# Two attention layers, a pooled feed-forward block and a mixture of experts

A Trainium2 kernel in raw Bass, and a series of changes to it. Each change is traced through the code, then its result is given.

The kernel runs two attention layers with an output stage each, a feed-forward block between them and a mixture of experts at the end, over B = 4 batches of S = 512 tokens. In `attention`, Tensor computes a maximum pass (`score_max`) two windows ahead of the transposed scores (`score_t`), Activation exponentiates into the ring `M.Pr`, and `product` accumulates in PSUM bank 6, with bank 7 copied out as the sums in layer 0. Banks 0 to 3 are shared by numbered uses (maxima, turns, projection pieces), which Tensor announces on `sm_ready` and Vector releases on `sm_free`. SP moves the stacked operands `Qs` and `Ks`, the maximum row and the sums by DMA. Inside a block, explicit semaphores order the engines against each other, with thresholds computed from the loop register inside `Fori`.

## The inputs

The reference program's inputs, by name, type and shape:

~~~text
L0_attn_x: float32 [4, 512, 128]
L0_attn_Wq: float32 [128, 512]
L0_attn_Wkv: float32 [128, 1024]
L0_attn_Wout: float32 [512, 128]
L0_attn_lambda_q1: float32 [32]
L0_attn_lambda_k1: float32 [32]
L0_attn_lambda_q2: float32 [32]
L0_attn_lambda_k2: float32 [32]
L0_attn_gamma: float32 [64]
L0_ffn_input_patterns: float32 [1024, 128]
L0_ffn_process_input_weights: float32 [512, 1024]
L0_ffn_process_values: float32 [512, 64]
L0_ffn_output_input_weights: float32 [1024, 64]
L0_ffn_output_patterns: float32 [1024, 128]
L1_attn_W_in: float32 [128, 384]
L1_attn_b_in: float32 [384]
L1_attn_W_out: float32 [128, 128]
L1_attn_b_out: float32 [128]
L1_attn_gamma: float32 [128]
L1_attn_beta: float32 [128]
L1_ffn_router_w: float32 [8, 128]
L1_ffn_w_fc: float32 [8, 512, 128]
L1_ffn_w_proj: float32 [8, 128, 512]
L1_ffn_shared_fc: float32 [512, 128]
L1_ffn_shared_proj: float32 [128, 512]
~~~

## The kernel

This version passes the check below. Parts that the changes do not touch are left out, as marked.

~~~python
from contextlib import ExitStack
import math
import numpy as np
import concourse.bass as bass
from concourse import mybir
F32 = mybir.dt.float32
F16 = mybir.dt.float16
ALU = mybir.AluOpType
ACT = mybir.ActivationFunctionType
AX = mybir.AxisListType
P = 128
D = 128
B = 4
S = 512
T = B * S
NT = T // P
TPB = S // P
BANK = 512
NQK = 16
H0, DH0, DV0 = 8, 32, 64
DH1 = 8
RD = DH1 // 2
LAMBDA_INIT = 0.8 - 0.6 * math.exp(-0.3)
SROWS = 96
PRING = 16
N_IN, N_PROC, N_OUT, D_PV = 1024, 512, 1024, 64
K_IN, K_PROC, K_OUT = N_IN // 8, N_PROC // 8, N_OUT // 8
NE, FF = 8, 512
NX = NE + 1
WSCALE = 64.0
MSHIFT = -3.0e38
EPS_LN, EPS_RMS = 1e-5, 1e-8
class Links:
    def __init__(self, eng, sem, base=0):
        self.eng, self.sem, self.base, self.n = eng, sem, base, 0
# ... lines 36 to 39 left out
class AttnPlan:
# ... lines 41 to 67 left out
    def before(self, w, last):
        return w * self.per_window + (0 if last else sum(1 for p in self.pieces if p[0] < w))
    def use(self, w, s, kind, i=0, last=False):
        n = self.before(w, last)
        for step in range(4):
            for pair in range(self.J // 2):
                if kind == "sm" and (step, pair) == (s, i):
                    return n
                n += 1
            if not last and (w, step) in self.pieces:
                if kind == "piece" and step == s:
                    return n
                n += 1
        assert kind == "tr"
        return n
def attention(nc, M, plan):
    A, L, J, W = plan, plan.layer, plan.J, plan.W
    PS = M.PS
    ctx = ExitStack()
    def sem(name):
        return ctx.enter_context(nc.semaphore(f"l{L}_{name}"))
    with ctx:
        weights_in = sem("weights_in")
        xb_in = sem("xb_in")
        stack_in = [sem(f"stack_in{g}") for g in range(W)]
        bounce_out = sem("bounce_out")
        max_in = [sem(f"max_in{p}") for p in range(2)]
        sums_out = [sem(f"sums_out{p}") for p in range(2)]
        sm_ready = sem("sm_ready")
        sm_free = sem("sm_free")
        st_ready = sem("st_ready")
        exp_done = sem("exp_done")
        pv_done = sem("pv_done")
        o_evac = sem("o_evac")
        hi_done = sem("hi_done")
        v_copied = sem("v_copied")
        own = sem("own")
        pool_own = sem("pool_own")
        carried = sem("carried")
        ready = sem("ready")
        block = ctx.enter_context(nc.Block())
        piece_order = list(A.pieces.values())
        @block.sync
        def _(sp):
            M.load_weights(sp, L, weights_in)
            def wait(s, value):
                sp.wait_ge(s, value)
                if not isinstance(value, int):
                    sp.sem_inc(carried, 1)
            def load_xb(b):
                if L == 0:
                    sp.dma_start(M.xb[:], M.xT_dram[:, bass.ds(b * S, S)]).then_inc(xb_in, 16)
                else:
                    sp.dma_start(M.xb[:], M.xT[:, bass.ds(b * S, S)]).then_inc(xb_in, 16)
            def load_stack(g):
                blocks = [(M.Qs, 0, 0), (M.Qs, 1, 0), (M.Qs, 2, 1), (M.Ks, 0, 2), (M.Ks, 1, 3), (M.Ks, 2, 2)]
                for stack, blk, part in blocks:
                    if L == 0:
                        hp, half = g // 2, g % 2
                        for j in range(J):
                            row = DH0 * (2 * j + half)
                            sp.dma_start(stack[DH0 * blk:DH0 * (blk + 1), g * J + j, :],
                                         M.qk[row:row + DH0, part, hp, :]).then_inc(stack_in[g], 16)
                    else:
                        src = M.qk_dram[part, g * J * DH1:(g + 1) * J * DH1, :]
                        sp.dma_start(stack[DH1 * blk:DH1 * (blk + 1), g * J:(g + 1) * J, :],
                                     src.rearrange("(h p) t -> p h t", p=DH1)).then_inc(stack_in[g], 16)
            def bounce(n):
                sp.dma_start(M.qk_dram.rearrange("k p t -> p k t"), M.qk[:, :, 0, :]).then_inc(bounce_out, 16)
                wait(bounce_out, 16 * (n + 1))
            def max_row(u, g, par):
                wait(sm_free, u + 1)
                sp.dma_start(M.Qs[SROWS:SROWS + 1, g * J:(g + 1) * J, :], M.mrow[par][0:4 * J, :])\
                  .then_inc(max_in[par], 16)
            load_xb(0)
            sp.wait_ge(ready, 1)
            sp.wait_ge(sm_free, A.NP)
            if L == 1:
                bounce(0)
            for g in range(W):
                load_stack(g)
            for g in range(2):
                max_row(A.NP + (g + 1) * A.per_window - 1, g, g % 2)
            def batch(b, last):
                base, stb = A.U0 + b * A.UB, 4 * J * W * b
                if not last:
                    wait(sm_free, base - 1)
                    load_xb(b + 1)
                for w in range(W):
                    if not last and w in A.loads:
                        if L == 1 and w == 1:
                            wait(sm_free, base + A.use(1, 2, "piece") + 1)
                            for g in range(W):
                                wait(stack_in[g], 16 * A.nd * (b + 1))
                            bounce(b + 1)
                        for g in A.loads[w]:
                            if L == 0:
                                wait(sm_free, base + A.use(1 if g < 4 else 5, 2, "piece") + 1)
                            wait(st_ready, stb + 4 * J * (g + 1))
                            load_stack(g)
                    if not (last and w >= W - 2):
                        max_row(base + A.use(w, 0, "tr", last=last), (w + 2) % W, w % 2)
                    if L == 0:
                        wait(o_evac, A.ecnt * (W * b + w + 1))
                        sp.dma_start(M.sums_dram[bass.ds(b, 1), w].rearrange("a t q -> (a t) q"),
                                     M.sums[w % 2][0:P:32, :]).then_inc(sums_out[w % 2], 16)
            with sp.Fori(0, B - 1) as b:
                batch(b, False)
            batch(B - 1, True)
            if L == 0:
                for par in range(2):
                    sp.wait_ge(sums_out[par], 16 * B * W // 2)
        @block.gpsimd
        def _(pool):
            if L == 0:
                nc.gpsimd.memset(M.ones[:], 1.0).then_inc(pool_own, 1)
                pool.wait_ge(pool_own, 1)
                nc.gpsimd.memset(M.Ks[SROWS:SROWS + 1], 1.0).then_inc(ready, 1)
            else:
                nc.gpsimd.memset(M.Qs[0:SROWS], 0.0).then_inc(pool_own, 1)
                pool.wait_ge(pool_own, 1)
                nc.gpsimd.memset(M.Ks[0:SROWS], 0.0).then_inc(ready, 1)
                pool.wait_ge(weights_in, 16 * M.n_weights[L])
                nc.gpsimd.tensor_tensor(M.x[:], M.x[:], M.x[:], ALU.add).then_inc(pool_own, 1)
                pool.wait_ge(pool_own, 2)
                nc.gpsimd.tensor_tensor(M.x[:], M.x[:], M.bo[:].rearrange("p (o d) -> p o d", o=1).broadcast_to([P, NT, D]),
                                        ALU.add)
        @block.tensor
        def _(pe):
            pe.sem_inc(pv_done, A.credit)
            pe.wait_ge(weights_in, M.n_weights[L] * 16)
            pe.wait_ge(ready, 1)
            def free(base, local):
                u = base + local
                if not (isinstance(u, int) and u < 2):
                    pe.wait_ge(sm_free, u - 1)
                return 2 * (local % 2)
            def score_max(base, local, g, qt, pair):
                bank = free(base, local)
# ... lines 207 to 211 left out
            def turn_max(base, local):
                pe.wait_ge(sm_free, base + local)
                bank = 2 * (local % 2)
                pe.transpose(PS[0:4 * J, bank, 0:P], M.negm[:, 0:4 * J], M.ident[:]).then_inc(sm_ready, 1)
            def piece(base, local, name, nb):
                pe.wait_ge(xb_in, 16 * (nb + 1))
                bank = free(base, local)
                if L == 0:
                    for i in range(2):
                        c = 2 * int(name[1]) + i
                        if name[0] == "v":
                            mm = pe.matmul(PS[:, bank + i, :], M.xb[:, c * P:(c + 1) * P], M.Wkv[:, 512:1024],
                                           start=True, stop=True)
                        else:
                            w_ = (M.Wq if name[0] == "q" else M.Wkv)[:, c * P:(c + 1) * P]
                            mm = pe.matmul(PS[:, bank + i, :], w_, M.xb[:], start=True, stop=True)
                elif name in ("q", "k"):
                    c = 0 if name == "q" else 1
                    pe.matmul(PS[:, bank, :], M.Win[:, c * D:(c + 1) * D], M.xb[:], start=True, stop=True)
                    mm = pe.matmul(PS[:, bank + 1, :], M.WinR[:, c * D:(c + 1) * D], M.xb[:], start=True, stop=True)
                else:
                    for i in range(2):
                        c = 2 * int(name[1]) + i
                        mm = pe.matmul(PS[:, bank + i, 0:D], M.xb[:, c * P:(c + 1) * P], M.Win[:, 2 * D:3 * D],
                                       start=True, stop=True)
                mm.then_inc(sm_ready, 1)
            def score_t(k, b):
                w, kt = k // 4, k % 4
                for j in range(J):
                    n, slot = k * J + j, w * J + j
                    nb = 4 * W * J * b + n
                    if not (isinstance(nb, int) and nb < 2):
                        pe.wait_ge(exp_done, nb - 1)
                    if j == 0 and kt == 0:
                        pe.wait_ge(max_in[w % 2], 16 * (W // 2 * b + w // 2 + 1))
                    pe.matmul(PS[:, 4 + n % 2, :], M.Ks[0:SROWS + 1, slot, kt * P:(kt + 1) * P],
                              M.Qs[0:SROWS + 1, slot, :], start=True, stop=True).then_inc(st_ready, 1)
            def product(k, b):
                w, kt = k // 4, k % 4
                if kt == 0:
                    pe.wait_ge(o_evac, A.ecnt * (W * b + w))
                    if w in (0, A.last_v):
                        pe.wait_ge(v_copied, 3 + 4 * b + (1 if w else 0))
                pe.wait_ge(exp_done, 4 * W * J * b + J * (k + 1))
                for j in range(J):
                    slot = (k * J + j) % PRING
                    if L == 0:
                        hp = w // 2
                        mm = pe.matmul(PS[64 * j:64 * j + 64, 6, :],
                                       M.V[:, kt, hp * P + DV0 * j:hp * P + DV0 * (j + 1)], M.Pr[:, slot, :],
                                       start=(kt == 0), stop=(kt == 3), skip_group_check=True)
                    else:
                        h = w * J + j
                        mm = pe.matmul(PS[32 * j:32 * j + 32, 6, :], M.V[:, kt, 32 * h:32 * h + 32], M.Pr[:, slot, :],
# ... lines 266 to 273 left out
            for i, name in enumerate(piece_order):
                piece(0, i, name, 0)
            for g in range(2):
                pe.wait_ge(stack_in[g], 16 * A.nd)
                for qt in range(4):
                    for pair in range(J // 2):
# ... lines 280 to 282 left out
            def batch(b, last):
                base = A.U0 + b * A.UB
                for k in range(4 * W):
                    w, s = k // 4, k % 4
                    if not (last and w >= W - 2):
                        g = (w + 2) % W
                        if s == 0:
                            pe.wait_ge(stack_in[g], 16 * A.nd * (b + (2 if w + 2 >= W else 1)))
                        for pair in range(J // 2):
                            score_max(base, A.use(w, s, "sm", pair, last), g, s, pair)
                    if not (last and k == 4 * W - 1):
                        score_t((k + 1) % (4 * W), b if k < 4 * W - 1 else b + 1)
                    if not last and (w, s) in A.pieces:
                        piece(base, A.use(w, s, "piece"), A.pieces[(w, s)], b + 1)
                    product(k, b)
                    if s == 3 and not (last and w >= W - 2):
                        turn_max(base, A.use(w, 0, "tr", last=last))
            with pe.Fori(0, B - 1) as b:
                batch(b, False)
            batch(B - 1, True)
        @block.scalar
        def _(act):
            def exps(k, b):
                for j in range(J):
                    n = k * J + j
                    nb = 4 * W * J * b + n
                    act.wait_ge(st_ready, nb + 1)
                    if j == 0:
                        act.wait_ge(pv_done, 4 * W * b + k + 1)
                    nc.scalar.activation(M.Pr[:, n % PRING, :], PS[:, 4 + n % 2, :], ACT.Exp, scale=A.scale)\
                      .then_inc(exp_done, 1)
            def high_parts(base, local, name):
                u = base + local
                bank = 2 * (local % 2)
                act.wait_ge(sm_ready, u + 1)
                c = 2 * int(name[1])
                part = 0 if name[0] == "q" else 2
                nc.scalar.activation(M.qk[:, part, c:c + 2, :], PS[:, bank:bank + 2, :], ACT.Copy).then_inc(hi_done, 1)
            if L == 0:
                for i, name in enumerate(piece_order):
                    if name[0] in "qk":
                        high_parts(0, i, name)
            exps(0, 0)
            def batch(b, last):
                base = A.U0 + b * A.UB
                for k in range(4 * W):
                    w, s = k // 4, k % 4
                    if k < 4 * W - 1:
                        exps(k + 1, b)
                    elif not last:
                        exps(0, b + 1)
                    if L == 0 and not last and (w, s) in A.pieces and A.pieces[(w, s)][0] in "qk":
                        name = A.pieces[(w, s)]
                        for g in range(4 * int(name[1]), 4 * int(name[1]) + 4):
                            act.wait_ge(stack_in[g], 16 * A.nd * (b + 1))
                        high_parts(base, A.use(w, s, "piece"), name)
                    if s == 3:
                        act.wait_ge(pv_done, A.credit + 4 * W * b + k + 1)
                        if L == 0:
                            nc.scalar.activation(M.o[:, w % 2, w // 2, bass.ds(b * S, S)], PS[:, 6, :], ACT.Copy)\
                              .then_inc(o_evac, 1)
                            act.wait_ge(sums_out[w % 2], 16 * (W // 2 * b + w // 2))
                            nc.scalar.activation(M.sums[w % 2][:], PS[:, 7, :], ACT.Copy).then_inc(o_evac, 1)
                        else:
                            nc.scalar.activation(M.o[:, w, bass.ds(b * S, S)], PS[:, 6, :], ACT.Copy)\
                              .then_inc(o_evac, 1)
            with act.Fori(0, B - 1) as b:
                batch(b, False)
            batch(B - 1, True)
        @block.vector
        def _(dve):
            def reduce(base, local, qt, pair):
                bank = 2 * (local % 2)
                dve.wait_ge(sm_ready, base + local + 1)
                cols = M.negm[:, 8 * pair:8 * pair + 8].rearrange("p (j q) -> p j q", q=4)[:, :, qt]
                nc.vector.tensor_reduce(cols, PS[:, bank:bank + 2, :], AX.X, ALU.max, negate=True).then_inc(sm_free, 1)
            def take_row(base, local, par, count):
                bank = 2 * (local % 2)
                dve.wait_ge(sm_ready, base + local + 1)
                dve.wait_ge(max_in[par], 16 * count)
                nc.vector.tensor_copy(M.mrow[par][0:4 * J, :], PS[0:4 * J, bank, 0:P]).then_inc(sm_free, 1)
            def piece(base, local, name, hi_count, own_base, b1):
                bank = 2 * (local % 2)
                u = base + local
                dve.wait_ge(sm_ready, u + 1)
                if L == 0 and name[0] == "v":
                    c = 2 * int(name[1])
                    nc.vector.tensor_copy(M.Vn[:, c:c + 2, :], PS[:, bank:bank + 2, :]).then_inc(sm_free, 1)
                elif L == 0:
                    c, part = 2 * int(name[1]), 0 if name[0] == "q" else 2
                    dve.wait_ge(hi_done, hi_count)
                    nc.vector.tensor_tensor(M.qk[:, part + 1, c:c + 2, :], PS[:, bank:bank + 2, :],
                                            M.qk[:, part, c:c + 2, :], ALU.subtract).then_inc(sm_free, 1)
                elif name[0] == "v":
                    for i in range(2):
                        c = 2 * int(name[1]) + i
                        dst = M.Vn[:, c, :].rearrange("p (h e) -> p h e", e=32)[:, :, 0:DH1]
                        last = nc.vector.tensor_tensor(dst, PS[:, bank + i, 0:D].rearrange("p (h e) -> p h e", e=DH1),
                                                       M.bv[:].rearrange("p (h e) -> p h e", e=DH1), ALU.add)
                    last.then_inc(sm_free, 1)
                else:
                    c, part = (0, 0) if name == "q" else (1, 2)
                    link = Links(dve, own, own_base)
                    dve.wait_ge(sm_free, u)
                    link(nc.vector.scalar_tensor_tensor(out=M.rot[:, 0, :], in0=PS[:, bank, :], scalar=M.bqk[:, c:c + 1],
                                                        in1=M.cos[:], op0=ALU.add, op1=ALU.mult))
# ... lines 389 to 391 left out
                    link(nc.vector.tensor_tensor(M.rot[:, 0, :], M.rot[:, 0, :], M.rot[:, 1, :], ALU.add))
                    dve.wait_ge(bounce_out, 16 * b1)
                    link(nc.vector.tensor_copy(M.qk[:, part, 0, :], M.rot[:, 0, :]))
                    nc.vector.tensor_tensor(M.qk[:, part + 1, 0, :], M.rot[:, 0, :], M.qk[:, part, 0, :],
                                            ALU.subtract).then_inc(sm_free, 1)
            def copy_v(region):
                cols = slice(region * P, (region + 1) * P)
# ... lines 399 to 406 left out
            for i, name in enumerate(piece_order):
                if name[0] in "qk":
                    hi0 += 1
                piece(0, i, name, hi0, own0 + 4 * i, 0)
            dve.wait_ge(sm_free, A.NP)
            for region in range(3):
                copy_v(region)
# ... lines 414 to 418 left out
            def batch(b, last):
                base = A.U0 + b * A.UB
                hi, ni = 0, 0
                for w in range(W):
                    for s in range(4):
                        if not (last and w >= W - 2):
                            for pair in range(J // 2):
                                reduce(base, A.use(w, s, "sm", pair, last), s, pair)
                        if s == 2 and w in A.vcopies and not (last and w > 1):
                            dve.wait_ge(pv_done, A.credit + 4 * W * b + A.vcopies[w][1])
                            if w > 1:
                                vl = max(p for p in A.pieces if A.pieces[p][0] == "v")
                                dve.wait_ge(sm_free, base + A.use(*vl, "piece") + 1)
                            for region in A.vregions[w]:
                                copy_v(region)
                        if not last and (w, s) in A.pieces:
                            name = A.pieces[(w, s)]
                            if name[0] in "qk":
                                hi += 1
                            piece(base, A.use(w, s, "piece"), name, hi0 + b * hi0 + hi, own0 + 8 * (b + 1) + 4 * ni, b + 1)
                            ni += 1
                    if not (last and w >= W - 2):
                        take_row(base, A.use(w, 0, "tr", last=last), w % 2, W // 2 * b + w // 2 + 1)
# ... lines 442 to 447 left out
def l0_output(nc, M):
    PS = M.PS
    HP = H0 // 2
    ctx = ExitStack()
    def sem(name):
        return ctx.enter_context(nc.semaphore(f"out0_{name}"))
# ... lines 454 to 457 left out
    with ctx:
# ... lines 459 to 527 left out
        def _(dve):
# ... lines 529 to 542 left out
            for b in range(B):
# ... lines 544 to 546 left out
                link(nc.vector.scalar_tensor_tensor(out=o[:, 1], in0=o[:, 1], scalar=M.nlam[:, 0:1],
                                                    in1=rsum[b % 2][:, :, 1, :], op0=ALU.mult, op1=ALU.mult))
                nc.vector.tensor_tensor(o[:, 0], o[:, 0], o[:, 1], ALU.add).then_inc(diff, 1)
            dve.wait_ge(rms, 1)
            link(nc.vector.tensor_scalar(M.crms[:], M.crms[:], EPS_RMS, None, ALU.add))
# ... lines 552 to 565 left out
        def _(act):
            act.wait_ge(own, 2)
            nc.scalar.activation(M.lams[:, 2:4], M.lams[:, 0:2], ACT.Exp).then_inc(lam_e, 1)
            for b in range(B):
                act.wait_ge(diff, b + 1)
                if b >= 2:
                    act.wait_ge(ms, b - 1)
                nc.scalar.activation(sqb[b % 2], M.o[:, 0, :, b * S:(b + 1) * S], ACT.Square).then_inc(sq, 1)
                act.wait_ge(ms, b + 1)
                if b >= 2:
                    act.wait_ge(ms_out, 32 * b)
                nc.scalar.activation(M.msb[b % 2][:], PS[:, b % 2, :], ACT.Copy).then_inc(ms_c, 1)
            act.wait_ge(ms_in, 16)
            nc.scalar.activation(M.crms[:], M.cms[:], ACT.Sqrt).then_inc(rms, 1)
            def take_yT(b):
                act.wait_ge(yT, b + 1)
                if b >= 2:
                    act.wait_ge(y, b - 1)
                nc.scalar.activation(M.yT[b % 2][:], PS[:, b % 2, :], ACT.Copy).then_inc(yT_c, 1)
            take_yT(0)
            for b in range(B):
                if b + 1 < B:
                    take_yT(b + 1)
                act.wait_ge(var, b + 1)
                nc.scalar.activation(M.std[:, 0:TPB], M.mv[:, 0:TPB, 1], ACT.Sqrt, bias=M.eps[:, 0:1]).then_inc(std, 1)
                act.wait_ge(x1T, b + 1)
                nc.scalar.activation(M.xT[:, b * S:(b + 1) * S], PS[:, 4 + b % 2, :], ACT.Copy).then_inc(x1T_c, 1)
# ... lines 593 to 630 left out
    def src(t):
        return M.x[:, first + t, :]
# ... lines 633 to 647 left out
def ffn(nc, M):
    PS = M.PS
    NTI, NTP, NTO = N_IN // P, N_PROC // P, N_OUT // P
    ctx = ExitStack()
    def sem(name):
        return ctx.enter_context(nc.semaphore(f"ffn_{name}"))
    with ctx:
# ... lines 655 to 728 left out
        def _(act):
            for b in range(B):
                for n in range(NTI):
                    i = b * NTI + n
                    act.wait_ge(acts, i + 1)
                    if i >= 2:
                        act.wait_ge(gelu, i - 1)
                    nc.scalar.activation(M.junk[i % 2][:], PS[:, i % 4, :], ACT.Gelu, accum_out=M.actsum[:, n, b:b + 1])\
                      .then_inc(gelu, 1)
            def take_cols(nt, count):
                act.wait_ge(repT, count)
                nc.scalar.activation(M.colb[:, 0:nt * B], PS[:, 6, 0:nt * B], ACT.Copy).then_inc(repT_c, 1)
            take_cols(NTI, 1)
            act.wait_ge(lin, 1)
            nc.scalar.activation(M.rowa[:, 0:N_PROC], PS[0:B, 0, :], ACT.Gelu).then_inc(lin_g, 1)
            act.wait_ge(pmax, 1)
            nc.scalar.activation(M.rowb[:, 0:N_PROC], M.rowa[:, 0:N_PROC], ACT.Exp, bias=M.tops[:, 8:9]).then_inc(pexp, 1)
            take_cols(NTP, 2)
            act.wait_ge(agg, 1)
            nc.scalar.activation(M.aggT[:], PS[0:D_PV, 7, 0:B], ACT.Copy).then_inc(agg_c, 1)
            act.wait_ge(lin, 2)
            nc.scalar.activation(M.rowa[:], PS[0:B, 1:3, :].rearrange("p a b -> p (a b)"), ACT.Gelu).then_inc(lin_g, 1)
            take_cols(NTO, 3)
            act.wait_ge(res, 1)
            nc.scalar.activation(M.res[:], PS[0:B, 3, 0:D], ACT.Copy).then_inc(res_c, 1)
            for i in range(2 * B):
                act.wait_ge(var, i + 1)
                nc.scalar.activation(M.std[:, 0:TPB], M.mv[:, 0:TPB, 1], ACT.Sqrt, bias=M.eps[:, 0:1]).then_inc(std, 1)
        @block.vector
        def _(dve):
# ... lines 759 to 775 left out
            def negate_max():
                nc.vector.tensor_scalar(M.tops[:, 8:9], M.tops[:, 0:1], -1.0, None, ALU.mult).then_inc(pmax, 1)
# ... lines 778 to 791 left out
            def take_xnT(b):
                dve.wait_ge(xnT, b + 1)
                nc.vector.tensor_scalar(M.xT[:, b * S:(b + 1) * S], PS[:, 4 + b % 2, :], M.gb1[:, 0:1], M.gb1[:, 1:2],
                                        ALU.mult, ALU.add).then_inc(xnT_c, 1)
            for b in range(B):
                x = M.x[:, TPB * b:TPB * (b + 1), :]
# ... lines 798 to 806 left out
def l1_output(nc, M):
    PS = M.PS
    ctx = ExitStack()
    def sem(name):
        return ctx.enter_context(nc.semaphore(f"out1_{name}"))
    with ctx:
# ... lines 813 to 870 left out
        def _(act):
            def take_x3T(b):
                act.wait_ge(x3T, b + 1)
                nc.scalar.activation(M.xT[:, b * S:(b + 1) * S], PS[:, 6, :], ACT.Copy).then_inc(x3T_c, 1)
                nc.scalar.activation(M.xTh[:, b * S:(b + 1) * S], PS[:, 6, :], ACT.Copy).then_inc(x3T_h, 1)
            nc.scalar.activation(M.fch[:], M.fc[:], ACT.Copy, scale=WSCALE).then_inc(wh, 1)
            nc.scalar.activation(M.prh[:], M.pr[:], ACT.Copy, scale=WSCALE).then_inc(wh, 1)
            for t in range(NT):
                act.wait_ge(cxT, t + 1)
                if t >= 2:
                    act.wait_ge(y, t - 1)
                nc.scalar.activation(M.cxT[t % 2][:], PS[:, 2 + t % 2, 0:P], ACT.Copy).then_inc(cxT_c, 1)
                if t % TPB == TPB - 1:
                    act.wait_ge(var, t // TPB + 1)
                    nc.scalar.activation(M.std[:, 0:TPB], M.mv[:, 0:TPB, 1], ACT.Sqrt, bias=M.eps[:, 0:1]).then_inc(std, 1)
                    if t > TPB:
                        take_x3T(t // TPB - 1)
            take_x3T(B - 1)
            act.wait_ge(lsub, 1)
            nc.scalar.activation(M.rt[:, 0], M.rt[:, 0], ACT.Exp).then_inc(lexp, 1)
        @block.vector
        def _(dve):
# ... lines 893 to 897 left out
            for t in range(NT):
# ... lines 899 to 903 left out
                dve.wait_ge(y, t + 1)
                nc.vector.tensor_tensor(M.x[:, t, :], M.x[:, t, :], PS[:, 4 + t % 2, 0:D], ALU.add).then_inc(y_added, 1)
                if t % TPB == TPB - 1:
                    b = t // TPB
# ... lines 908 to 922 left out
            dve.wait_ge(lexp, 1)
            link(nc.vector.tensor_reduce(two, prob, AX.X, ALU.add))
            link(nc.vector.reciprocal(three, two))
            link(nc.vector.tensor_tensor(prob, prob, spread(three, NE), ALU.mult))
# ... lines 927 to 931 left out
            link(nc.vector.tensor_tensor(M.eq[:], M.eq[:], tri, ALU.mult))
            link(nc.vector.tensor_tensor(M.gt[:], M.gt[:], M.eq[:], ALU.add))
            link(nc.vector.tensor_reduce(M.rt[:, 1], M.gt[:], AX.X, ALU.add))
            link(nc.vector.scalar_tensor_tensor(out=M.rt[:, 1], in0=M.rt[:, 1], scalar=1.5, in1=prob,
                                                op0=ALU.is_lt, op1=ALU.mult))
            link(nc.vector.tensor_reduce(one, M.rt[:, 1], AX.X, ALU.add))
            link(nc.vector.tensor_scalar(one, one, 1e-9, None, ALU.max))
            link(nc.vector.reciprocal(two, one))
# ... lines 940 to 942 left out
def moe(nc, M):
    PS = M.PS
    NF = FF // P
    U = NX * NF
    HB, OB = 3, 3
    ctx = ExitStack()
    def sem(name):
        return ctx.enter_context(nc.semaphore(f"moe_{name}"))
    with ctx:
        h_ready = sem("h_ready")
        h_free = sem("h_free")
        sq_done = sem("sq_done")
        hi_done = sem("hi_done")
        lo_done = sem("lo_done")
        p_done = sem("p_done")
        o_free = sem("o_free")
        own = sem("own")
        var = sem("var")
        std = sem("std")
        carried = sem("carried")
        y_ready = sem("y_ready")
        y_out = sem("y_out")
        block = ctx.enter_context(nc.Block())
        NL = 1 + 1 + 1
        @block.tensor
        def _(pe):
            pe.sem_inc(p_done, 2)
            def hidden(u, g):
                e, f = u // NF, u % NF
                pe.wait_ge(h_free, U * g + u + 1)
                cols = slice(e * FF + f * P, e * FF + (f + 1) * P)
                xh, xl = M.xTh[:, bass.ds(g * S, S)], M.xTl[:, bass.ds(g * S, S)]
                out = PS[:, u % HB, :]
                pe.matmul(out, M.fch[:, cols], xh, start=True, stop=False)
                pe.matmul(out, M.fch[:, cols], xl, start=False, stop=False)
                pe.matmul(out, M.fcl[:, cols], xh, start=False, stop=True).then_inc(h_ready, 1)
            def project(u, g):
                e, f = u // NF, u % NF
                if f == 0:
                    pe.wait_ge(o_free, NX * g + e + 1)
                pe.wait_ge(lo_done, 2 + U * g + u + 1)
                hh, hl = M.hh[u % 2], M.hl[u % 2]
                for t in range(TPB):
                    out = PS[:, 4 + e % OB, t * D:(t + 1) * D]
                    cols = slice(t * P, (t + 1) * P)
                    w = (e * NF + f) * D
                    pe.matmul(out, hh[:, cols], M.prh[:, w:w + D], start=(f == 0 and t == 0), stop=False,
                              skip_group_check=True)
                    pe.matmul(out, hh[:, cols], M.prl[:, w:w + D], start=False, stop=False, skip_group_check=True)
                    mm = pe.matmul(out, hl[:, cols], M.prh[:, w:w + D], start=False, stop=(f == NF - 1 and t == TPB - 1),
                                   skip_group_check=True)
                mm.then_inc(p_done, 1)
            with pe.Fori(0, B) as g:
                hidden(0, g)
                hidden(1, g)
                for u in range(U):
                    if u + 2 < U:
                        hidden(u + 2, g)
                    project(u, g)
        @block.scalar
        def _(act):
            act.sem_inc(h_free, HB)
            with act.Fori(0, B) as g:
                for u in range(U):
                    n = U * g + u
                    act.wait_ge(h_ready, n + 1)
                    act.wait_ge(sq_done, n + 1)
                    nc.scalar.activation(M.r[u % 2][:], PS[:, u % HB, :], ACT.Relu, scale=1.0 / WSCALE).then_inc(h_free, 1)
                    act.wait_ge(h_free, HB + n + 1)
                    act.wait_ge(p_done, n + 1)
                    nc.scalar.activation(M.hh[u % 2][:], M.r[u % 2][:], ACT.Square).then_inc(hi_done, 1)
                act.wait_ge(var, g + 1)
                nc.scalar.activation(M.std[:, 0:TPB], M.mv[:, 0:TPB, 1], ACT.Sqrt, bias=M.eps[:, 0:1]).then_inc(std, 1)
        @block.gpsimd
        def _(pool):
            pool.sem_inc(sq_done, 2)
            with pool.Fori(0, B) as g:
                for u in range(U):
                    n = U * g + u
                    pool.wait_ge(h_free, HB + n + 1)
                    pool.wait_ge(lo_done, n + 1)
                    nc.gpsimd.tensor_tensor(M.sq[u % 2][:], M.r[u % 2][:], M.r[u % 2][:], ALU.mult).then_inc(sq_done, 1)
        @block.vector
        def _(dve):
            dve.sem_inc(lo_done, 2)
            dve.sem_inc(o_free, OB)
            def combine(e, g):
                dve.wait_ge(p_done, 2 + U * g + NF * (e + 1))
                dve.wait_ge(o_free, OB + NX * g + e)
                for t in range(TPB):
                    prev = M.xg[:, t, :] if e == 0 else M.acc[:, t, :]
                    ins = nc.vector.scalar_tensor_tensor(out=M.acc[:, t, :], in0=PS[:, 4 + e % OB, t * D:(t + 1) * D],
                                                         scalar=M.cg[:, t, e:e + 1], in1=prev, op0=ALU.mult, op1=ALU.add)
                ins.then_inc(o_free, 1)
            with dve.Fori(0, B) as g:
                link = Links(dve, own, g * NL)
                nc.vector.tensor_copy(M.cg[:], M.comb[:, bass.ds(TPB * g, TPB), :])
                link(nc.vector.tensor_copy(M.xg[:], M.x[:, bass.ds(TPB * g, TPB), :]))
                for u in range(U):
                    n = U * g + u
                    dve.wait_ge(sq_done, 2 + n + 1)
                    dve.wait_ge(hi_done, n + 1)
                    dve.wait_ge(p_done, n + 1)
                    nc.vector.tensor_tensor(M.hl[u % 2][:], M.sq[u % 2][:], M.hh[u % 2][:], ALU.subtract).then_inc(lo_done, 1)
                    if u % NF == 1 and u > NF:
                        combine(u // NF - 1, g)
                combine(NX - 1, g)
                dve.wait_ge(o_free, OB + NX * (g + 1))
                for t in range(TPB):
                    ins = nc.vector.bn_stats(M.stats[:, t, :], M.acc[:, t, :])
                link(ins)
                dve.sem_inc(carried, 1)
                for t in range(TPB):
                    ins = nc.vector.bn_aggr(M.mv[:, t, :], M.stats[:, t, :])
                ins.then_inc(var, 1)
                dve.wait_ge(std, g + 1)
                link(nc.vector.reciprocal(M.rstd[:, 0:TPB], M.std[:, 0:TPB]))
                dve.wait_ge(y_out, 16 * g)
                for t in range(TPB):
                    ins = nc.vector.tensor_scalar(M.y[:, t, :], M.acc[:, t, :], M.mv[:, t, 0:1], M.rstd[:, t:t + 1],
                                                  ALU.subtract, ALU.mult)
                ins.then_inc(y_ready, 1)
                assert link.n == NL
        @block.sync
        def _(sp):
            with sp.Fori(0, B) as g:
                sp.wait_ge(y_ready, g + 1)
                sp.dma_start(M.out_dram[bass.ds(g, 1)].rearrange("b (t p) d -> p (b t) d", p=P), M.y[:]).then_inc(y_out, 16)
            sp.wait_ge(y_out, 16 * B)
class Memory:
    pass
def build(nc, I, out, debug=None):
    M = Memory()
    M.out_dram = out
    with ExitStack() as ctx:
        def sb(name, shape, dt=F32):
            return ctx.enter_context(nc.sbuf_tensor(name, shape, dt))
        def dram(name, shape, dt=F32):
            return nc.dram_tensor(name, shape, dt, kind="Internal").ap()
        M.PS = ctx.enter_context(nc.psum_tensor("PS", [P, 8, BANK], F32))
# ... lines 1083 to 1107 left out
        M.ffn_in = ctx.enter_context(nc.semaphore("ffn_in"))
        M.n_weights = {}
        M.piwT = M.qk[:].rearrange("p a b c -> p (a b c)").bitcast(F32).rearrange("p (n c) -> p n c", c=N_PROC)
        with ExitStack() as l0:
            def sb0(name, shape, dt=F32):
                return l0.enter_context(nc.sbuf_tensor(name, shape, dt))
# ... lines 1114 to 1124 left out
            with ExitStack() as o0:
                M.Wout = M.Wq[:].rearrange("p (h n) -> p h n", n=D)
                kv = M.Wkv
                small = o0.enter_context(nc.sbuf_tensor("small0", [P, 64], F32))
# ... lines 1129 to 1132 left out
                M.yT = [M.xb, o0.enter_context(nc.sbuf_tensor("yT1", [P, S], F32))]
# ... lines 1134 to 1145 left out
        with ExitStack() as fc:
            def sbf(name, shape, dt=F32):
                return fc.enter_context(nc.sbuf_tensor(name, shape, dt))
# ... lines 1149 to 1165 left out
                def _(sp):
                    sp.dma_start(M.patT[:], I["patT"]).then_inc(M.ffn_in, 16)
                    sp.dma_start(M.oiwT[0:D_PV, :], I["oiwT"]).then_inc(M.ffn_in, 16)
                    sp.dma_start(M.opat[:], I["opat"].rearrange("(n p) c -> p n c", p=P)).then_inc(M.ffn_in, 16)
                    sp.dma_start(M.pv[:], I["pv"].rearrange("(n p) c -> p n c", p=P)).then_inc(M.ffn_in, 16)
                    sp.dma_start(M.sel[:], I["sel"]).then_inc(M.ffn_in, 16)
                    sp.dma_start(M.gb1[:], I["gb1"]).then_inc(M.ffn_in, 16)
# ... lines 1173 to 1175 left out
        with ExitStack() as l1:
            def sb1(name, shape, dt=F32):
                return l1.enter_context(nc.sbuf_tensor(name, shape, dt))
# ... lines 1179 to 1184 left out
            with ExitStack() as l1a:
                def sba(name, shape, dt=F32):
                    return l1a.enter_context(nc.sbuf_tensor(name, shape, dt))
                M.o = sba("o1", [P, 4, T])
                with ExitStack() as at:
                    def sbt(name, shape, dt=F32):
                        return at.enter_context(nc.sbuf_tensor(name, shape, dt))
# ... lines 1192 to 1196 left out
                    def load_l1(sp, layer, sem):
# ... lines 1198 to 1203 left out
                        for e in range(NX):
                            w = I["fcT"][e] if e < NE else I["sfcT"]
                            sp.dma_start(M.fc[:, e * FF:(e + 1) * FF], w).then_inc(sem, 16)
                            w = I["prT"][e] if e < NE else I["sprT"]
                            sp.dma_start(M.pr[:, e * FF:(e + 1) * FF].rearrange("p (f d) -> p f d", d=D),
                                         w.rearrange("(f p) d -> p f d", p=P)).then_inc(sem, 16)
                        for dst, src in [(M.Wo1, I["Wo1"]), (M.rT, I["rT"]), (M.tri, I["tri"])]:
                            sp.dma_start(dst[:], src).then_inc(sem, 16)
                    M.n_weights[1] = 7 + 2 * NX + 3
                    M.load_weights = load_l1
                    attention(nc, M, AttnPlan(1))
                    if debug == "o1":
                        return M
                ringf = M.Pr[:].rearrange("p a b -> p (a b)")
                ring = ringf.bitcast(F16)
                NW = NX * FF
                M.fch, M.fcl = ring[:, 0:NW], ring[:, NW:2 * NW]
                M.prh = ring[:, 2 * NW:3 * NW]
                with ExitStack() as po:
                    def sbp(name, shape, dt=F32):
                        return po.enter_context(nc.sbuf_tensor(name, shape, dt))
                    M.rden = sbp("rden", [P, 16])
# ... lines 1226 to 1243 left out
                    M.cg = vn[:, 1536:1536 + TPB * NX].rearrange("p (t e) -> p t e", e=NX)
                    if debug == "x3":
                        return M
                    moe(nc, M)
    return M
def kernel(**inputs):
    import concourse.bacc as bacc
    from concourse.bass_utils import run_bass_kernel_spmd
    def row(name):
        return np.asarray(inputs[name])
    def laid(a):
        return np.ascontiguousarray(a)
    x = row("L0_attn_x").reshape(T, D)
    Win = row("L1_attn_W_in")
# ... lines 1258 to 1274 left out
    arrays = {
# ... lines 1276 to 1278 left out
        "gamma0": laid(np.tile(row("L0_attn_gamma"), 2)[:, None]),
# ... lines 1280 to 1291 left out
        "cos": laid(np.tile(cos, (D // DH1, 1))), "sin": laid(np.tile(sin, (D // DH1, 1))),
        "tri": laid(np.tile(np.tril(np.ones((NE, NE), np.float32), -1).reshape(1, -1), (P, 1))),
# ... lines 1294 to 1296 left out
    for name, a in arrays.items():
        a = np.ascontiguousarray(a)
        maps[f"in_{name}"] = a
        I[name] = nc.dram_tensor(f"in_{name}", a.shape, mybir.dt.from_np(a.dtype), kind="ExternalInput").ap()
    out = nc.dram_tensor("out_0", (B, S, D), F32, kind="ExternalOutput").ap()
# ... lines 1302 to 1305 left out
~~~

## The check

Each version is built for the chip and then run in the instruction-level simulator with its race detector on. The run must end, and the outputs must be finite and agree with the reference within bounds. A version can fail by a data race (a PSUM bank conflict among them), a semaphore race, a deadlock, NaN or inf, wrong values, a read of memory that it has not written, or a refusal by the build. The simulator fills memory that was never written with NaN and refuses most reads of bytes that still belong to an earlier tile.

## Change 1, to the kernel above

This one passes the check and is taken as given; a later change starts from it.

~~~diff
--- before.py
+++ after.py
@@ -134,9 +134,9 @@
                                      src.rearrange("(h p) t -> p h t", p=DH1)).then_inc(stack_in[g], 16)
             def bounce(n):
                 sp.dma_start(M.qk_dram.rearrange("k p t -> p k t"), M.qk[:, :, 0, :]).then_inc(bounce_out, 16)
-                wait(bounce_out, 16 * (n + 1))
+                sp.wait_ge(bounce_out, 16 * (n + 1))
             def max_row(u, g, par):
-                wait(sm_free, u + 1)
+                sp.wait_ge(sm_free, u + 1)
                 sp.dma_start(M.Qs[SROWS:SROWS + 1, g * J:(g + 1) * J, :], M.mrow[par][0:4 * J, :])\
                   .then_inc(max_in[par], 16)
             load_xb(0)
@@ -151,7 +151,7 @@
             def batch(b, last):
                 base, stb = A.U0 + b * A.UB, 4 * J * W * b
                 if not last:
-                    wait(sm_free, base - 1)
+                    sp.wait_ge(sm_free, base - 1)
                     load_xb(b + 1)
                 for w in range(W):
                     if not last and w in A.loads:
@@ -162,8 +162,8 @@
                             bounce(b + 1)
                         for g in A.loads[w]:
                             if L == 0:
-                                wait(sm_free, base + A.use(1 if g < 4 else 5, 2, "piece") + 1)
-                            wait(st_ready, stb + 4 * J * (g + 1))
+                                sp.wait_ge(sm_free, base + A.use(1 if g < 4 else 5, 2, "piece") + 1)
+                            sp.wait_ge(st_ready, stb + 4 * J * (g + 1))
                             load_stack(g)
                     if not (last and w >= W - 2):
                         max_row(base + A.use(w, 0, "tr", last=last), (w + 2) % W, w % 2)
~~~

## Change 2, on top of change 1

~~~diff
--- before.py
+++ after.py
@@ -103,17 +103,12 @@
         v_copied = sem("v_copied")
         own = sem("own")
         pool_own = sem("pool_own")
-        carried = sem("carried")
         ready = sem("ready")
         block = ctx.enter_context(nc.Block())
         piece_order = list(A.pieces.values())
         @block.sync
         def _(sp):
             M.load_weights(sp, L, weights_in)
-            def wait(s, value):
-                sp.wait_ge(s, value)
-                if not isinstance(value, int):
-                    sp.sem_inc(carried, 1)
             def load_xb(b):
                 if L == 0:
                     sp.dma_start(M.xb[:], M.xT_dram[:, bass.ds(b * S, S)]).then_inc(xb_in, 16)
@@ -156,9 +151,9 @@
                 for w in range(W):
                     if not last and w in A.loads:
                         if L == 1 and w == 1:
-                            wait(sm_free, base + A.use(1, 2, "piece") + 1)
+                            sp.wait_ge(sm_free, base + A.use(1, 2, "piece") + 1)
                             for g in range(W):
-                                wait(stack_in[g], 16 * A.nd * (b + 1))
+                                sp.wait_ge(stack_in[g], 16 * A.nd * (b + 1))
                             bounce(b + 1)
                         for g in A.loads[w]:
                             if L == 0:
@@ -168,7 +163,7 @@
                     if not (last and w >= W - 2):
                         max_row(base + A.use(w, 0, "tr", last=last), (w + 2) % W, w % 2)
                     if L == 0:
-                        wait(o_evac, A.ecnt * (W * b + w + 1))
+                        sp.wait_ge(o_evac, A.ecnt * (W * b + w + 1))
                         sp.dma_start(M.sums_dram[bass.ds(b, 1), w].rearrange("a t q -> (a t) q"),
                                      M.sums[w % 2][0:P:32, :]).then_inc(sums_out[w % 2], 16)
             with sp.Fori(0, B - 1) as b:
@@ -1051,7 +1046,6 @@
                 for t in range(TPB):
                     ins = nc.vector.bn_stats(M.stats[:, t, :], M.acc[:, t, :])
                 link(ins)
-                dve.sem_inc(carried, 1)
                 for t in range(TPB):
                     ins = nc.vector.bn_aggr(M.mv[:, t, :], M.stats[:, t, :])
                 ins.then_inc(var, 1)
@@ -1212,8 +1206,6 @@
                     M.n_weights[1] = 7 + 2 * NX + 3
                     M.load_weights = load_l1
                     attention(nc, M, AttnPlan(1))
-                    if debug == "o1":
-                        return M
                 ringf = M.Pr[:].rearrange("p a b -> p (a b)")
                 ring = ringf.bitcast(F16)
                 NW = NX * FF
~~~

The change removes the `wait` helper and attention's `carried`, makes the remaining helper calls bare `sp.wait_ge`, and drops `moe`'s `carried` increment and the `"o1"` debug return. Two things are to be checked: whether every `stack_in` wait before `bounce(b + 1)` holds back the rewrite of `qk_dram`, and whether `bn_aggr` reads `M.stats` only after all `bn_stats` writes, by `link` alone.

In layer 1 `load_stack` reads `qk_dram` with six DMAs per group, each adding 16 to `stack_in[g]`. Every group is loaded once before the loop and once per trip for batch `b + 1`. At `w == 1` of trip `b`, ahead of that trip's loads, `b + 1` loads per group have been issued. `sp.wait_ge(stack_in[g], 16 * A.nd * (b + 1))` asks for the full count of all of them, for each of the `W` groups. These waits precede `bounce(b + 1)` in SP's stream, so every read of `qk_dram` has landed before it is rewritten. The helper's increment came after the wait.

In `moe`, four `bn_stats` write `M.stats`, and only the last goes through `link`. It is the second of `NL` = 3 links, so on `own`, with base `g * NL`, it stands for 3g + 2. The Trainium skill's page "VectorE: DVE Perf Modes" says that a semaphore or one intervening Vector instruction removes the stale same-engine read. The `bn_stats` of entries 0 to 2 come before the last one in Vector's stream, so the semaphore on the last one covers all four entries. The removed `carried` increment waited for nothing.

Verdict: it passes the check.

Result: the version passed the check.

## Change 3, on top of change 2

~~~diff
--- before.py
+++ after.py
@@ -183,8 +183,6 @@
                 pool.wait_ge(pool_own, 1)
                 nc.gpsimd.memset(M.Ks[0:SROWS], 0.0).then_inc(ready, 1)
                 pool.wait_ge(weights_in, 16 * M.n_weights[L])
-                nc.gpsimd.tensor_tensor(M.x[:], M.x[:], M.x[:], ALU.add).then_inc(pool_own, 1)
-                pool.wait_ge(pool_own, 2)
                 nc.gpsimd.tensor_tensor(M.x[:], M.x[:], M.bo[:].rearrange("p (o d) -> p o d", o=1).broadcast_to([P, NT, D]),
                                         ALU.add)
         @block.tensor
@@ -954,7 +952,6 @@
         own = sem("own")
         var = sem("var")
         std = sem("std")
-        carried = sem("carried")
         y_ready = sem("y_ready")
         y_out = sem("y_out")
         block = ctx.enter_context(nc.Block())
~~~

The change removes the Pool instruction that adds `M.x` to itself in layer 1, with its `pool_own` wait, and the unused declaration of `carried` in `moe`. Two things are to be checked: whether `M.x` after the `M.bo` addition holds the residual that `l1_output` must add to, and whether that addition needs no ordering beyond the `weights_in` wait.

In layer 1 of the version it starts from, Pool doubles `M.x` in place, waits for `pool_own` at 2 and adds `M.bo`. `l1_output` then adds `PS[:, 4 + t % 2, 0:D]`, call it y, to `M.x[:, t, :]`. The sum was 2x + bo + y. With the first `tensor_tensor` removed it is x + bo + y, so one whole copy of the residual is missing from every row.

The remaining Pool addition reads `M.x` and `M.bo`. The two memsets before it touch `M.Qs` and `M.Ks`, and `pool.wait_ge(weights_in, 16 * M.n_weights[L])` asks for all the layer's loads. Its former producer on Pool is gone, so the ordering is complete; only the value is wrong.

`moe` copies `M.x` into `M.xg`, takes it as `prev` for expert 0, and normalises `M.acc` into `M.y`, which goes to `M.out_dram`. Subtracting a row's mean and multiplying by `M.rstd` would cancel a common scale. Here x alone is halved against bo and y, so the rows change in direction. The output has wrong values.

Verdict: it gives wrong values.

Result: the version gave wrong values.

~~~text
output 0 (4, 512, 128): relative error 3.619e-01 (under 2e-2 is asked for); farthest at (3, 478, 101): 0.06472869962453842 for -2.6281607151031494
~~~

## Change 4, to the kernel above

~~~diff
--- before.py
+++ after.py
@@ -323,6 +323,7 @@
                     if name[0] in "qk":
                         high_parts(0, i, name)
             exps(0, 0)
+            act.sem_inc(o_evac, 1)
             def batch(b, last):
                 base = A.U0 + b * A.UB
                 for k in range(4 * W):
~~~

The change makes Activation increment `o_evac` once by itself after `exps(0, 0)`, in both layers, and leaves all waits on that semaphore as they were. Two things are to be checked: whether the `o_evac` wait in `product` implies that banks 6 and 7 have been evacuated, and whether the one before the `sums_dram` DMA implies that `M.sums[w % 2]` has been written.

Activation now adds one to `o_evac` after `exps(0, 0)`. In layer 0 each window then adds two: first the copy of `PS[:, 6, :]` into `M.o`, then the copy of `PS[:, 7, :]` into `M.sums[w % 2]`. `product` for window 1 of the first batch waits for 2, which the extra one and the bank 6 copy supply. The wait stands for bank 6 but no longer for bank 7. The layer 0 matmuls printed there write bank 6, which that count still covers. In layer 1 the threshold is a whole window short, but layer 0 runs first.

SP waits for `A.ecnt * (W * b + w + 1)` before the `sums_dram` DMA, which is 2 in window 0 of the first batch. The extra one and the bank 6 copy make 2. The copy into `M.sums[0]` would make it 3, and SP does not wait for that. SP's preceding wait, in `max_row`, is on `sm_free`, which Vector increments. So the DMA may read `M.sums[0][0:P:32, :]` while Activation is still writing it: a data race in the first window.

Verdict: it fails with a data race.

Result: the version failed with a data race.

~~~text
RaceCondition: Single-core race (core 0)
READ(sums0) without proper synchronization with prior op WRITE(sums0) which is Activation instruction #17, but this READ is only synchronized with Activation instructions through #16. The current op is SDMA packets on HWDGE queue of SP (qSPDynamicHW) engines 0,1,2,3 (#105 on engine 0).
Prior Instruction I-1778 : ACT Activation wait:S[l0_sums_out0]>=R[Activation_tmp_1775] out=[dt.float32@sums0_set:[[512, 128], [1, 512]]] in=[dt.float32@PS_set+3584:[[4096, 128], [1, 512]], 0, 1, 0] func=ActivationFunctionType.Copy  update:S[l0_o_evac]++1
[cut]
~~~
